# A change to a kernel

A Trainium2 kernel in raw Bass. Each change is traced through the code before it is run; then its result is given, and at the end why.

## The inputs

From the reference program:

~~~python
kernel_name = 'mk_vit_tower_cls_d1_tok_img1024_r4_720e75'
~~~

The reference program's inputs, by name, type and shape:

~~~text
x: float32 [32, 3, 96, 96]
cls_tok: float32 [1, 1, 256]
L0_tok_W: float32 [256, 768]
L0_tok_b: float32 [256]
L0_tok_pos_embd: float32 [1, 36, 256]
L0_attn_Wq: float32 [256, 256]
L0_attn_Wk: float32 [256, 256]
L0_attn_Wv: float32 [256, 256]
L0_attn_Wo: float32 [256, 256]
L0_attn_Wg1: float32 [256, 16]
L0_attn_Wg2: float32 [16, 256]
L0_attn_ln_w: float32 [256]
L0_attn_ln_b: float32 [256]
L0_ffn_gate_weight: float32 [32, 256]
L0_ffn_gate_bias: float32 [32]
L0_ffn_w_gate: float32 [32, 256, 128]
L0_ffn_w_up: float32 [32, 256, 128]
L0_ffn_w_down: float32 [32, 128, 256]
L0_ffn_shared_w_gate: float32 [256, 128]
L0_ffn_shared_w_up: float32 [256, 128]
L0_ffn_shared_w_down: float32 [128, 256]
L0_ffn_anchor_w_gate: float32 [16, 256, 64]
L0_ffn_anchor_w_up: float32 [16, 256, 64]
L0_ffn_anchor_w_down: float32 [16, 64, 256]
~~~

## The kernel

This version passes the check below. Parts that the changes do not touch are left out, as marked.

~~~python
from contextlib import ExitStack
import numpy as np
import concourse.bass as bass
from concourse import mybir
F32 = mybir.dt.float32
I32 = mybir.dt.int32
U32 = mybir.dt.uint32
ALU = mybir.AluOpType
ACT = mybir.ActivationFunctionType
AX = mybir.AxisListType
P = 128
D = 256
KC = D // P
IMAGES, PATCHES = 32, 36
SEQ = PATCHES + 1
TOKENS = IMAGES * SEQ
PC = 3 * 16 * 16 // P
HEADS, HD = 16, 16
TT = 3 * SEQ
TP = 112
TILES = [TT] * (IMAGES // 3) + [IMAGES % 3 * SEQ]
NT = len(TILES)
BLOCKS = [[0, 1, 2, 3], [4, 5, 6, 7], [8, 9, 10]]
BT = 4 * TT
EPS = 1e-5
EXPERTS, GROUPS, TOPK = 32, 4, 6
GE = EXPERTS // GROUPS
ANCHORS = 16
LISTS = EXPERTS + ANCHORS
CHOICES = TOPK + 1
ROUTED_SCALE, ANCHOR_ALPHA = 0.2, 0.1
HIDDEN, ANCHOR_HIDDEN = P, P // 2
UP_COLS, ANCHOR_UP_COLS = KC * 2 * HIDDEN, KC * 2 * ANCHOR_HIDDEN
WX, ANCHOR_WX = UP_COLS + D, ANCHOR_UP_COLS + D
W_COLS = EXPERTS * WX + ANCHORS * ANCHOR_WX
LIST_ROWS = TOKENS
DUMMY_ROW = LISTS * LIST_ROWS
ROW = D + LISTS + 1
ROUTED_TILES = (TOKENS * TOPK + EXPERTS * (P - 1)) // P
ANCHOR_TILES = (TOKENS + ANCHORS * (P - 1)) // P
XT = ROUTED_TILES + ANCHOR_TILES
CH = 4
FILL_ROW = NT * TP
SUM_ROWS = 11 * P
EARLY_COLS = 23276
PIECES = [(0, 4), (4, 8), (8, 10), (10, NT)]
assert FILL_ROW + P <= SUM_ROWS
TABLE_AFTER = 8
BIG = 3.0e38
assert CH == 4 and XT % CH == 0
def cols(t):
    return (t % 4) * TT
def build(nc, pt, wt, posr, brow, wqkv, wo, wg1, wg2, lnwb, gwt, gbias, sgu, sd, wx,
          ident_c, cmask_c, hmask_c, cs_c, before_c, small_c, out):
    with ExitStack() as ctx:
        def sb(name, shape, dt=F32):
            return ctx.enter_context(nc.sbuf_tensor(name, shape, dt))
        def sem(name):
            return ctx.enter_context(nc.semaphore(name))
        W = sb("W", [P, W_COLS])
        taken = [W_COLS - EARLY_COLS]
        late = [taken[0]]
        def early(shape):
            n = int(np.prod(shape))
            v = W[:, taken[0]:taken[0] + n]
            taken[0] += n
            assert taken[0] <= W_COLS
            if len(shape) == 2:
                return v.rearrange("p (a b) -> p a b", b=shape[1])
            if len(shape) == 3:
                return v.rearrange("p (a b c) -> p a b c", b=shape[1], c=shape[2])
            return v
        patches = early([2, PC, BT])
        w_patch = early([PC, D])
# ... lines 75 to 95 left out
        ln_wb = sb("ln_wb", [P, KC, 2])
        w_route = sb("w_route", [P, KC, EXPERTS])
        bias_rt = sb("bias_rt", [P, EXPERTS])
        w_sgu = sb("w_sgu", [P, KC, D])
        w_sd = sb("w_sd", [P, D])
# ... lines 101 to 104 left out
        before = sb("before", [P, P])
# ... lines 106 to 112 left out
        xrow_i = xrow[:, :, :].bitcast(I32)
        x2T = sb("x2T", [P, KC, TOKENS])
        g1T = sb("g1T", [HD, 2, TT])
        e_sb = sb("e_sb", [P, 2 * HEADS * TT])
# ... lines 117 to 120 left out
        nwt_i = nwt[:, :, :].bitcast(I32)
        sig = sb("sig", [P, 4, EXPERTS])
        sc = sb("sc", [P, 4, EXPERTS])
        top8 = sb("top8", [P, 4 * GROUPS, 8])
        gs = sb("gs", [P, 4, 4 * GROUPS])
# ... lines 126 to 139 left out
        table = sb("table", [1, 3, P], I32)
        fresh, dups = (v[:, :, :].rearrange("p k e -> p (k e)") for v in (sig, sc))
        padrow = sb("padrow", [P, ROW])
        padrow_i = padrow[:, :].bitcast(I32)
        at = [0]
        def later(n):
            v = e_sb[:, at[0]:at[0] + n]
            at[0] += n
            assert at[0] <= 2 * HEADS * TT
            return v
        G = later(4 * ROW).rearrange("p (u r) -> p u r", u=4)
        GT = later(2 * D).rearrange("p (u k s) -> p u k s", u=2, k=KC)
        S = later(2 * P).rearrange("p (u s) -> p u s", u=2)
        H = later(2 * P).rearrange("p (u s) -> p u s", u=2)
        HT = later(2 * P).rearrange("p (u s) -> p u s", u=2)
        UPW = sb("UPW", [P, 2, UP_COLS])
        Y = later(4 * D).rearrange("p (u s) -> p u s", u=4)
# ... lines 157 to 161 left out
        B = [ctx.enter_context(nc.psum_tensor(f"B{i}", [P, 512], F32)) for i in range(8)]
        rows_d = nc.dram_tensor("rows_d", [DUMMY_ROW + P, ROW], F32).ap()
        sums_d = [nc.dram_tensor(f"sums{c}_d", [SUM_ROWS, D], F32).ap() for c in range(CH)]
# ... lines 165 to 173 left out
        x2_ok, x2T_ps, x2T_ok = sem("x2_ok"), sem("x2T_ps"), sem("x2T_ok")
        rt_ps, rt_ok, ch_ok, ch_done, rank_ps, slot_ok = (sem("rt_ps"), sem("rt_ok"), sem("ch_ok"), sem("ch_done"), sem("rank_ps"), sem("slot_ok"))
        dchain, ln_ok = sem("dchain"), sem("ln_ok")
        ini, ini_d = sem("ini"), sem("ini_d")
        scat, scat_anchor, empty = sem("scat"), sem("scat_anchor"), sem("empty")
        cols_ok, table_ps, table_ok = sem("cols_ok"), sem("table_ps"), sem("table_ok")
        sgu_ps, ssilu_ok, sh_ok, shT_ps, shT_ok, sd_ps, hs_ok = (
            sem("sgu_ps"), sem("ssilu_ok"), sem("sh_ok"), sem("shT_ps"), sem("shT_ok"), sem("sd_ps"), sem("hs_ok"))
        g_ld = [sem(f"g_ld{u}") for u in range(4)]
        T_ps, gt_ok, U_ps, silu_ok, H_ok, upw_ok, D_ps, Y_ok = (
            sem("T_ps"), sem("gt_ok"), sem("U_ps"), sem("silu_ok"), sem("H_ok"), sem("upw_ok"), sem("D_ps"), sem("Y_ok"))
        added = [sem(f"added{c}") for c in range(CH)]
        meta_ok = sem("meta_ok")
        fin_ld = [(sem(f"fin_ld{q}a"), sem(f"fin_ld{q}b")) for q in range(len(PIECES))]
        fin_ok, fin_pair, out_st = sem("fin_ok"), sem("fin_pair"), sem("out_st")
        block = ctx.enter_context(nc.Block())
        def group_wait(eng, s, n):
            if n > 0:
                eng.wait_ge(s, n)
        def is_anchor(i, anchor):
            return i >= ROUTED_TILES if isinstance(i, int) else anchor
        def groups(eng, body):
            def straight(lo, hi):
                for i in range(lo, hi):
                    body(i, i, i >= ROUTED_TILES)
            def loop(lo, hi, anchor):
                with eng.Fori(lo // 4, hi // 4) as j:
                    for u in range(4):
                        body(4 * j + u, u + 4, anchor)
            last_routed = (ROUTED_TILES - 2) // 4 * 4
            first_anchor = -(-(ROUTED_TILES + 2) // 4) * 4
            straight(0, 4)
            loop(4, last_routed, False)
            straight(last_routed, first_anchor)
            loop(first_anchor, XT - 4, True)
            straight(XT - 4, XT)
        def entry(engine, q, i, top):
            return nc.values_load(table[0:1, q, bass.ds(i, 1)], engines=(engine,), min_val=0, max_val=top,
                                  skip_runtime_bounds_check_because="the table is computed within these bounds")
        def load_chunk(eng, c):
            eng.dma_start(w_patch[:, c, :], wt[:, c, :]).then_inc(chunk[c], 16)
            eng.dma_start(patches[:, 0, c, :], pt[:, c, 0:BT]).then_inc(chunk[c], 16)
        EMBED_BANK = [0, 1, 2, 3]
        EMBED_BANK_LATER = [7, 6, 7, 6]
        def up_bank(t):
            return B[(6 if t < 4 else 4) + t % 2]
        @block.sync
        def _(sp):
            def load_patches(b):
                n = sum(TILES[t] for t in BLOCKS[b])
                sp.dma_start(patches[:, b % 2, :, 0:n], pt[:, :, b * BT:b * BT + n]).then_inc(ld[f"patch{b}"], 16)
            for c in range(0, PC, 2):
                load_chunk(sp, c)
            for dst, src in ((posb, posr), (brow_sb, brow)):
                sp.dma_start(dst[:, :], src).then_inc(ld["first"], 16)
            for dst, src in ((ident, ident_c), (small, small_c)):
                sp.dma_start(dst[:, :], src).then_inc(ld["consts"], 16)
            sp.dma_start(w_qkv[:, :, :], wqkv).then_inc(ld["consts"], 16)
            sp.dma_start(cossin[:, :, :], cs_c).then_inc(ld["consts"], 16)
            for dst, src in ((causal, cmask_c), (hmask, hmask_c), (before, before_c), (w_g2, wg2), (bias_rt, gbias),
                             (w_sd, sd)):
                sp.dma_start(dst[:, :], src).then_inc(ld["rest"], 16)
            for dst, src in ((w_o, wo), (w_g1, wg1), (ln_wb, lnwb), (w_route, gwt), (w_sgu, sgu)):
                sp.dma_start(dst[:, :, :], src).then_inc(ld["rest"], 16)
            load_patches(1)
            sp.wait_ge(ini, 4)
            sp.dma_start(rows_d[0:DUMMY_ROW, :].rearrange("(l r) n -> r l n", r=LIST_ROWS)[0:P, :, :],
                         padrow[:, :].unsqueeze(1).to_broadcast([P, LISTS, ROW])).then_inc(empty, 16)
            sp.dma_start(W[:, 0:late[0]], wx[:, 0:late[0]]).then_inc(ld["lists"], 16)
            for c in range(CH):
                sp.dma_start(sums_d[c].rearrange("(a p) n -> p a n", p=P),
                             padrow[:, 0:D].unsqueeze(1).to_broadcast([P, SUM_ROWS // P, D])).then_inc(ini_d, 16)
            sp.dma_start(rows_d[DUMMY_ROW:DUMMY_ROW + P, :], padrow[:, :]).then_inc(ini_d, 16)
            sp.wait_ge(emb_ps, len(BLOCKS[0]))
            load_patches(2)
            def load_late(part):
                lo, hi = late[part], late[part + 1]
                sp.dma_start(W[:, lo:hi], wx[:, lo:hi]).then_inc(ld[f"late{part}"], 16)
            sp.wait_ge(h_emb, NT)
            load_late(0)
            sp.wait_ge(og_ok, NT)
            load_late(1)
            sp.wait_ge(slot_ok, NT)
            load_late(2)
            sp.wait_ge(scat, 16 * NT * TOPK)
            sp.wait_ge(ini_d, 16 * (CH + 1))
            sp.wait_ge(table_ok, 1)
            def load_rows(i, u, anchor):
                if isinstance(i, int) and i == ROUTED_TILES:
                    sp.wait_ge(scat_anchor, 16 * NT)
                if not isinstance(i, int) or i >= 4:
                    sp.wait_ge(T_ps, i - 3)
                    sp.wait_ge(meta_ok, i - 3)
                else:
                    sp.wait_ge(en_ok, 4 * NT)
                row = entry(mybir.EngineType.SP, 1, i, DUMMY_ROW)
                sp.dma_start(G[:, u % 4, :], rows_d[bass.ds(row, P), :]).then_inc(g_ld[u % 4], 16)
# ... lines 271 to 279 left out
            for q, (lo, hi) in enumerate(PIECES):
                sp.wait_ge(fin_ok, q + 1)
                sp.dma_start(out_v[:, lo:hi, :], h[0:TP, lo:hi, :]).then_inc(out_st, 16)
            sp.wait_ge(out_st, 16 * len(PIECES))
        @block.gpsimd
        def _(pool):
            pool.memset(ones[:, :], 1.0).then_inc(ini, 1)
            pool.memset(padrow[:, 0:ROW - 1], 0.0)
            pool.iota(padrow_i[:, ROW - 1:ROW], pattern=[[0, 1]], base=FILL_ROW, channel_multiplier=1).then_inc(ini, 1)
            pool.memset(xrow[:, :, D + EXPERTS:D + LISTS], ANCHOR_ALPHA)
            pool.iota(xrow_i[:, :, ROW - 1], pattern=[[TP, NT]], base=0, channel_multiplier=1).then_inc(ini, 1)
            pool.memset(h[:, :, :], 0.0).then_inc(ini, 1)
            pool.wait_ge(ini, 4)
            pool.wait_ge(ld["rest"], 16 * 11)
            def split_heads(t):
                n = TILES[t]
                pool.wait_ge(qkT_ok, t + 1)
                if t >= 2:
                    pool.wait_ge(en_ps, 4 * (t - 1))
                for k in range(KC):
                    pool.tensor_tensor(q_heads[:, t % 2, 8 * k:8 * k + 8, 0:n],
                                       qT[:, t % 2, k, 0:n].unsqueeze(1).to_broadcast([P, 8, n]),
                                       hmask[:, :].unsqueeze(2).to_broadcast([P, 8, n]), ALU.mult).then_inc(qh_ok, 1)
            def scatter(t, choices, done):
                n = TILES[t]
                for j in choices:
                    pool.indirect_dma_start(rows_d, bass.IndirectOffsetOnAxis(ap=slot[0:n, t, j:j + 1], axis=0),
                                            xrow[0:n, t, :], None).then_inc(done, 16)
            for b, tiles in enumerate(BLOCKS):
                for t in tiles:
                    split_heads(t)
                if b == 1:
                    pool.wait_ge(empty, 16)
                if b:
                    for t in BLOCKS[b - 1]:
                        pool.wait_ge(slot_ok, t + 1)
                        scatter(t, range(TOPK), scat)
                        scatter(t, [TOPK], scat_anchor)
            for t in BLOCKS[-1]:
                pool.wait_ge(slot_ok, t + 1)
                scatter(t, range(TOPK), scat)
            for t in BLOCKS[-1]:
                scatter(t, [TOPK], scat_anchor)
            def add_rows(i, u, anchor):
                c = u % CH
                pool.wait_ge(Y_ok, i + 1)
                pool.nop(nofuse=True)
                pool.indirect_dma_start(sums_d[c], bass.IndirectOffsetOnAxis(ap=tok[:, c:c + 1], axis=0),
                                        Y[:, c, :], None, compute_op=ALU.add).then_inc(added[c], 16)
            groups(pool, add_rows)
            for q, (lo, hi) in enumerate(PIECES):
                pool.wait_ge(fin_ld[q][1], 16 * 2)
                pool.tensor_tensor(sums[:, 2, lo:hi, :], sums[:, 2, lo:hi, :], sums[:, 3, lo:hi, :],
                                   ALU.add).then_inc(fin_pair, 1)
        @block.tensor
        def _(pe):
            def out_project(t):
                n = TILES[t]
                pe.wait_ge(ynT_ok, t + 1)
                if t >= 2:
                    pe.wait_ge(h2_ok, t - 1)
                for k in range(KC):
                    m = pe.matmul(B[4 + t % 2][0:n, 0:D], ynT[:, t % 2, k, 0:n], w_o[:, k, :],
                                  start=k == 0, stop=k == KC - 1)
                m.then_inc(wo_ps, 1)
            def route(t):
                n, r = TILES[t], t * TT
                pe.wait_ge(x2T_ok, t + 1)
                if t >= 2:
                    pe.wait_ge(rt_ok, t - 1)
                for k in range(KC):
                    m = pe.matmul(B[t % 2][0:n, 0:EXPERTS], x2T[:, k, r:r + n], w_route[:, k, :],
                                  start=k == 0, stop=k == KC - 1)
                m.then_inc(rt_ps, 1)
            def rank(t):
                n, at = TILES[t], t % 4 * P
                pe.wait_ge(ch_ok, t + 1)
                pe.matmul(B[7][0:n, at:at + LISTS], before[0:n, 0:n], chosen[0:n, t % 4, :], start=True, stop=True)
                pe.matmul(B[7][:, at + LISTS:at + 2 * LISTS], ones[0:n, :], chosen[0:n, t % 4, :],
                          start=True, stop=True).then_inc(rank_ps, 1)
            def embed(t, bank):
                n, b = TILES[t], t // 4
                pe.wait_ge(ld[f"patch{b}"], 16)
                for c in range(PC):
                    m = pe.matmul(B[bank][0:n, 0:D], patches[:, b % 2, c, cols(t):cols(t) + n], w_patch[:, c, :],
                                  start=c == 0, stop=c == PC - 1)
                m.then_inc(emb_ps, 1)
            def transpose2(bank, src, n, done):
                for k in range(KC):
                    m = pe.transpose(bank[:, k * TT:k * TT + n], src[0:n, k * P:(k + 1) * P], ident[0:n, 0:n])
                m.then_inc(done, 1)
            def project(t):
                n = TILES[t]
                for ps, lo, hi, done in ((B[4 + t % 2], 0, 2 * D, qk_ps), (B[6 + t % 2], 2 * D, 3 * D, v_ps)):
                    for k in range(KC):
                        m = pe.matmul(ps[0:n, 0:hi - lo], xnT[:, k, cols(t):cols(t) + n], w_qkv[:, k, lo:hi],
                                      start=k == 0, stop=k == KC - 1)
                    m.then_inc(done, 1)
                if t >= 2:
                    pe.wait_ge(gate_ok, t - 1)
                for k in range(KC):
                    m = pe.matmul(B[t % 2][0:HD, D:D + n], w_g1[:, k, :], xnT[:, k, cols(t):cols(t) + n],
                                  start=k == 0, stop=k == KC - 1)
                m.then_inc(g1_ps, 1)
            def gate(t):
                n = TILES[t]
                pe.wait_ge(g1_ok, t + 1)
                if t >= 2:
                    pe.wait_ge(gate_ok, t - 1)
                pe.matmul(B[t % 2][0:n, 0:D], g1T[:, t % 2, 0:n], w_g2[:, :], start=True, stop=True).then_inc(gate_ps, 1)
            def qk_transpose(t):
                n = TILES[t]
                pe.wait_ge(rope_ok, t + 1)
                if t >= 2:
                    pe.wait_ge(qkT_ok, t - 1)
                for k in range(2 * KC):
                    m = pe.transpose(B[2 + t % 2][:, k * TT:k * TT + n], qk[0:n, t % 4, k * P:(k + 1) * P],
                                     ident[0:n, 0:n])
                m.then_inc(qkT_ps, 1)
            def energies(t):
                n = TILES[t]
                for g in range(4):
                    i = 4 * t + g
                    if g % 2 == 0:
                        pe.wait_ge(qh_ok, 2 * t + g // 2 + 1)
                    if i >= 3:
                        pe.wait_ge(en_ok, i - 2)
                    pe.matmul(B[4 + i % 3][0:n, 0:4 * n], kT[:, t % 2, g // 2, 0:n],
                              q_heads[:, t % 2, 4 * g:4 * g + 4, 0:n],
                              start=True, stop=True).then_inc(en_ps, 1)
            def attend(t):
                n = TILES[t]
                pe.wait_ge(en_ok, 4 * t + 4)
                if t >= 2:
                    pe.wait_ge(og_ok, t - 1)
                for hd in range(HEADS):
                    m = pe.matmul(B[t % 2][0:n, hd * HD:(hd + 1) * HD], energy[0:n, t % 2, hd, 0:n],
                                  v_sb[0:n, t % 4, hd * HD:(hd + 1) * HD], start=True, stop=True)
                m.then_inc(av_ps, 1)
            def s_up(t):
                n, r = TILES[t], t * TT
                if t >= 2:
                    pe.wait_ge(sh_ok, t - 1)
                for k in range(KC):
                    m = pe.matmul(up_bank(t)[0:n, 0:D], x2T[:, k, r:r + n], w_sgu[:, k, :],
                                  start=k == 0, stop=k == KC - 1)
                m.then_inc(sgu_ps, 1)
            def s_transpose(t):
                n = TILES[t]
                pe.wait_ge(sh_ok, t + 1)
                if t >= 2:
                    pe.wait_ge(shT_ok, t - 1)
                pe.transpose(B[2 + t % 2][:, 0:n], H[0:n, t % 2, :], ident[0:n, 0:n]).then_inc(shT_ps, 1)
            def s_down(t):
                n = TILES[t]
                pe.wait_ge(shT_ok, t + 1)
                if t >= 2:
                    pe.wait_ge(hs_ok, t - 1)
                pe.matmul(B[t % 2][0:n, 0:D], HT[:, t % 2, 0:n], w_sd[:, :],
                          start=True, stop=True).then_inc(sd_ps, 1)
            for tiles, c in [(BLOCKS[0][:3], c) for c in range(PC)] + [(BLOCKS[0][3:], c) for c in range(PC)]:
                pe.wait_ge(chunk[c], 32)
                for t in tiles:
                    m = pe.matmul(B[EMBED_BANK[t]][0:TILES[t], 0:D], patches[:, 0, c, cols(t):cols(t) + TILES[t]],
                                  w_patch[:, c, :], start=c == 0, stop=c == PC - 1)
                    if c == PC - 1:
                        m.then_inc(emb_ps, 1)
            pe.wait_ge(ld["consts"], 16 * 4)
            pe.wait_ge(ini, 4)
            for b, tiles in enumerate(BLOCKS):
                t0, t1 = tiles[0], tiles[-1] + 1
                for t in tiles:
                    pe.wait_ge(xn_ok, t + 1)
                    if t >= 2:
                        pe.wait_ge(xnT_ok, t - 1)
                    transpose2(B[2 + t % 2], xn[:, t % 4, :], TILES[t], xnT_ps)
                if b == 0:
                    pe.wait_ge(ld["rest"], 16 * 11)
                else:
                    pe.wait_ge(rt_ok, t0)
                for t in tiles:
                    pe.wait_ge(xnT_ok, t + 1)
                    if t >= 2:
                        pe.wait_ge(qk_ok, t - 1)
                        pe.wait_ge(v_ok, t - 1)
                        pe.wait_ge(g1_ok, t - 1)
                    project(t)
                    if t > t0:
                        gate(t - 1)
                    if t == t0 + 2:
                        qk_transpose(t0)
                gate(t1 - 1)
                qk_transpose(t0 + 1)
                if b:
                    pe.wait_ge(v_ok, t1)
                    for t in BLOCKS[b - 1]:
                        rank(t)
                pe.wait_ge(qk_ok, t1)
                pe.wait_ge(v_ok, t1)
                for t in tiles:
                    if t > t0 and t + 1 < t1:
                        qk_transpose(t + 1)
                    energies(t)
                    if t == t0:
                        pe.wait_ge(gate_ok, t1)
                    if t > t0:
                        attend(t - 1)
                following = BLOCKS[b + 1] if b + 1 < len(BLOCKS) else []
                if following:
                    if b:
                        pe.wait_ge(slot_ok, t0)
                    embed(t1, EMBED_BANK_LATER[0])
                attend(t1 - 1)
                if following:
                    embed(t1 + 1, EMBED_BANK_LATER[1])
                else:
                    pe.wait_ge(slot_ok, t0)
                    s_up(0)
                    s_up(1)
                for t in tiles:
                    pe.wait_ge(yn_ok, t + 1)
                    if t >= 2:
                        pe.wait_ge(ynT_ok, t - 1)
                    transpose2(B[2 + t % 2], xn[:, t % 4, :], TILES[t], ynT_ps)
                    if t > t0:
                        out_project(t - 1)
                out_project(t1 - 1)
# ... lines 507 to 509 left out
                if not following:
# ... lines 511 to 519 left out
                    pe.wait_ge(hs_ok, 2)
                for t in tiles:
                    pe.wait_ge(x2_ok, t + 1)
                    if t >= 2:
                        pe.wait_ge(x2T_ok, t - 1)
                    transpose2(B[2 + t % 2], xrow[:, t, :], TILES[t], x2T_ps)
                    if t > t0:
                        route(t - 1)
                route(t1 - 1)
            def table_rows():
                pe.wait_ge(cols_ok, 1)
                for q in range(3):
                    pe.matmul(B[6][0:1, q * P:(q + 1) * P], tcol[:, q:q + 1], ident[:, :], start=True, stop=True)
                pe.matmul(B[6][:, 3 * P:4 * P], ones[:, :], dups[:, :], start=True, stop=True).then_inc(table_ps, 1)
            pe.wait_ge(h2_ok, NT)
            pe.wait_ge(rt_ok, NT)
            s_transpose(2)
            s_transpose(3)
# ... lines 538 to 540 left out
            s_down(3)
            for t in BLOCKS[-1]:
                rank(t)
            for t in range(6, NT):
# ... lines 545 to 559 left out
            def turn_rows(i, u):
                pe.wait_ge(g_ld[u % 4], (i - u % 4) * 4 + 16)
                for k in range(KC):
                    m = pe.transpose(B[u % 2][:, k * P:(k + 1) * P], G[:, u % 4, k * P:(k + 1) * P], ident[:, :])
                m.then_inc(T_ps, 1)
            def up(i, u, anchor):
                pe.wait_ge(gt_ok, i + 1)
                pe.wait_ge(upw_ok, i + 1)
                parts = 1 if anchor else 2
                for m in range(parts):
                    for k in range(KC):
                        at = (k * parts + m) * P
                        mm = pe.matmul(B[2 + u % 2][:, m * P:(m + 1) * P], UPW[:, u % 2, at:at + P], GT[:, u % 2, k, :],
                                       start=k == 0, stop=k == KC - 1)
                mm.then_inc(U_ps, 1)
            def down(i, u, anchor):
                size, at = (ANCHOR_WX, ANCHOR_UP_COLS) if anchor else (WX, UP_COLS)
                e = entry(mybir.EngineType.PE, 0, i, W_COLS - size)
                pe.wait_ge(H_ok, i + 1)
                pe.matmul(B[6 + u % 2][:, 0:D], H[:, u % 2, :], W[:, bass.ds(e, size)][:, at:at + D],
                          start=True, stop=True).then_inc(D_ps, 1)
            def list_tile(i, u, anchor):
                up(i, u, anchor)
                if not isinstance(i, int) or i + 2 < XT:
                    turn_rows(i + 2, u + 2)
                if not isinstance(i, int) or i >= 1:
                    down(i - 1, u - 1, is_anchor(i - 1, anchor))
            turn_rows(0, 0)
            turn_rows(1, 1)
            groups(pe, list_tile)
            down(XT - 1, XT - 1, True)
        @block.scalar
        def _(act):
            for c in range(1, PC, 2):
                load_chunk(act, c)
            def gate_tanh(t):
                n = TILES[t]
                act.wait_ge(gate_ps, t + 1)
                act.activation(gate_th[0:n, t % 4, :], B[t % 2][0:n, 0:D], ACT.Tanh, scale=0.5).then_inc(gate_ok, 1)
            def copy2(dst, bank, n, s, v, done):
                act.wait_ge(s, v)
                act.copy(dst, bank[:, 0:KC * TT].rearrange("p (k t) -> p k t", k=KC)[:, :, 0:n]).then_inc(done, 1)
            def normal(dst, src, t, done):
                n = TILES[t]
                act.activation(dst, src, ACT.Identity, scale=nwt[0:n, 1, t % 4:t % 4 + 1],
                               bias=nwt[0:n, 3, t % 4:t % 4 + 1]).then_inc(done, 1)
            def s_silu(t):
                n = TILES[t]
                act.wait_ge(sgu_ps, t + 1)
                if t >= 2:
                    act.wait_ge(sh_ok, t - 1)
                act.activation(S[0:n, t % 2, :], up_bank(t)[0:n, 0:P], ACT.Silu).then_inc(ssilu_ok, 1)
            def s_copy(t):
                n = TILES[t]
                act.wait_ge(shT_ps, t + 1)
                if t >= 2:
                    act.wait_ge(sd_ps, t - 1)
                act.copy(HT[:, t % 2, 0:n], B[2 + t % 2][:, 0:n]).then_inc(shT_ok, 1)
            def qk_copy(t):
                n = TILES[t]
                act.wait_ge(qkT_ps, t + 1)
                if t >= 2:
                    act.wait_ge(en_ps, 4 * (t - 1))
                act.copy(qT[:, t % 2, :, 0:n], B[2 + t % 2][:, 0:KC * TT]
                         .rearrange("p (k t) -> p k t", k=KC)[:, :, 0:n])
                act.copy(kT[:, t % 2, :, 0:n], B[2 + t % 2][:, KC * TT:2 * KC * TT]
                         .rearrange("p (k t) -> p k t", k=KC)[:, :, 0:n]).then_inc(qkT_ok, 1)
            for b, tiles in enumerate(BLOCKS):
                t0, t1 = tiles[0], tiles[-1] + 1
                def x_copy(t):
                    copy2(xnT[:, :, cols(t):cols(t) + TILES[t]], B[2 + t % 2], TILES[t], xnT_ps, t + 1, xnT_ok)
                act.wait_ge(ln_ok, 3 * b + 1)
                if b:
                    act.wait_ge(ynT_ps, t0)
                for t in tiles:
                    normal(xn[0:TILES[t], t % 4, :], h[0:TILES[t], t, :], t, xn_ok)
                    if t > t0:
                        x_copy(t - 1)
                x_copy(t1 - 1)
                for t in tiles:
                    n = TILES[t]
                    act.wait_ge(qk_ps, t + 1)
                    act.activation(qk[0:n, t % 4, :], B[4 + t % 2][0:n, :], ACT.Silu).then_inc(qk_ok, 1)
                    act.wait_ge(v_ps, t + 1)
                    act.copy(v_sb[0:n, t % 4, :], B[6 + t % 2][0:n, 0:D]).then_inc(v_ok, 1)
                    act.wait_ge(g1_ps, t + 1)
                    if t >= 2:
                        act.wait_ge(gate_ps, t - 1)
                    act.copy(g1T[:, t % 2, 0:n], B[t % 2][0:HD, D:D + n]).then_inc(g1_ok, 1)
                    if t > t0:
                        gate_tanh(t - 1)
                    if t == t0 + 2:
                        qk_copy(t0)
                gate_tanh(t1 - 1)
                for t in tiles[1:]:
                    qk_copy(t)
                def yn_copy(t):
                    n = TILES[t]
                    act.wait_ge(ynT_ps, t + 1)
                    if t >= 2:
                        act.wait_ge(wo_ps, t - 1)
                    for k in range(KC):
                        m = act.activation(ynT[:, t % 2, k, 0:n], B[2 + t % 2][:, k * TT:k * TT + n], ACT.Identity,
                                           scale=ln_wb[:, k, 0:1], bias=ln_wb[:, k, 1:2])
                    m.then_inc(ynT_ok, 1)
                if t1 == NT:
                    s_silu(0)
                    s_silu(1)
                act.wait_ge(ln_ok, 3 * b + 2)
                for t in tiles:
                    normal(xn[0:TILES[t], t % 4, :], xn[0:TILES[t], t % 4, :], t, yn_ok)
                    if t > t0:
                        yn_copy(t - 1)
                yn_copy(t1 - 1)
                def x2_copy(t):
                    n, r = TILES[t], t * TT
                    copy2(x2T[:, :, r:r + n], B[2 + t % 2], n, x2T_ps, t + 1, x2T_ok)
                if t1 == NT:
                    s_copy(0)
                    s_copy(1)
                    s_silu(2)
                    s_silu(3)
                act.wait_ge(ln_ok, 3 * b + 3)
                for t in tiles:
                    normal(xrow[0:TILES[t], t, 0:D], h[0:TILES[t], t, :], t, x2_ok)
                    if t > t0:
                        x2_copy(t - 1)
                x2_copy(t1 - 1)
                for t in tiles:
                    n = TILES[t]
                    act.wait_ge(rt_ps, t + 1)
                    if b:
                        act.wait_ge(ch_done, b)
                    act.activation(sig[0:n, t % 4, :], B[t % 2][0:n, 0:EXPERTS], ACT.Sigmoid).then_inc(rt_ok, 1)
            for t in (2, 3):
                s_copy(t)
            for t in (4, 5):
                s_silu(t)
            for t in range(6, NT):
                s_copy(t - 2)
                s_silu(t)
            s_copy(NT - 2)
            s_copy(NT - 1)
            def list_weights(i, anchor):
                size = ANCHOR_WX if anchor else WX
                return W[:, bass.ds(entry(mybir.EngineType.Activation, 0, i, W_COLS - size), size)]
            def copy_up(weights, u, anchor):
                n = ANCHOR_UP_COLS if anchor else UP_COLS
                act.copy(UPW[:, u % 2, 0:n], weights[:, 0:n]).then_inc(upw_ok, 1)
            def hidden_silu(i, u, anchor):
                n = ANCHOR_HIDDEN if anchor else HIDDEN
                ahead = not isinstance(i, int) or i + 2 < XT
                if ahead:
                    weights = list_weights(i + 2, is_anchor(i + 2, anchor))
                act.wait_ge(U_ps, i + 1)
                act.activation(S[0:n, u % 2, :], B[2 + u % 2][0:n, 0:P], ACT.Silu).then_inc(silu_ok, 1)
                if ahead:
                    copy_up(weights, u + 2, is_anchor(i + 2, anchor))
                if not isinstance(i, int) or i >= 1:
                    weigh(i - 1, u - 1)
            def weigh(i, u):
                act.wait_ge(D_ps, i + 1)
                act.wait_ge(meta_ok, i + 1)
                if not isinstance(i, int) or i >= CH:
                    act.wait_ge(added[u % 4], (i - u % 4) * (16 // CH))
                act.copy(tok[:, u % 4:u % 4 + 1], tok_of[:, bass.ds(i, 1)])
                act.activation(Y[:, u % 4, :], B[6 + u % 2][:, 0:D], ACT.Copy, scale=wcol[:, bass.ds(i, 1)]).then_inc(Y_ok, 1)
            act.wait_ge(ld["lists"], 16)
            for part in range(3):
                act.wait_ge(ld[f"late{part}"], 16)
            act.wait_ge(table_ok, 1)
            copy_up(list_weights(0, False), 0, False)
            copy_up(list_weights(1, False), 1, False)
            groups(act, hidden_silu)
            weigh(XT - 1, XT - 1)
        @block.vector
        def _(dve):
            count, norms = [0], [0]
            def step(ins):
                count[0] += 1
                ins.then_inc(dchain, 1)
                dve.wait_ge(dchain, count[0])
            def stat(src, t, w=0):
                n = TILES[t]
                step(dve.bn_stats(stats[0:n, t % 4, :], src))
                step(dve.bn_aggr(mv[0:n, w, t % 4, :], stats[0:n, t % 4, :]))
            def deviations(k, eps, w=0):
                v, y, a = nwt[:, 0, 0:k], nwt[:, 1, 0:k], nwt[:, 2, 0:k]
                vi, yi = nwt_i[:, 0, 0:k], nwt_i[:, 1, 0:k]
                step(dve.tensor_scalar(v, mv[:, w, 0:k, 1], eps, None, ALU.add))
                step(dve.tensor_scalar(yi, vi, -0.5, float(0x5F3759DF), ALU.mult, ALU.add))
                for _ in range(3):
                    step(dve.scalar_tensor_tensor(a, y, -0.5, y, ALU.mult, ALU.mult))
                    step(dve.tensor_tensor(a, a, v, ALU.mult))
                    step(dve.scalar_tensor_tensor(y, a, 1.5, y, ALU.add, ALU.mult))
                norms[0] += 1
                dve.scalar_tensor_tensor(nwt[:, 3, 0:k], mv[:, w, 0:k, 0], -1.0, y, ALU.mult, ALU.mult).then_inc(ln_ok, 1)
                dve.wait_ge(ln_ok, norms[0])
            def choose(b):
                t0, k, n = BLOCKS[b][0], len(BLOCKS[b]), TT
                t1 = t0 + k
                s, sct = sig[0:n, 0:k, :], sc[0:n, 0:k, :]
                g0, g1, g2, g3 = (gs[0:n, q, 0:GROUPS * k] for q in range(4))
                by_group = sct.rearrange("p k (g e) -> p (k g) e", g=GROUPS)
                pair = [n, k, GROUPS, GROUPS]
                g0_t = g0.rearrange("p (k g) -> p k g", k=k)
                ahead, tie = cmp[0:n, 0, 0:k], cmp[0:n, 1, 0:k]
                dve.wait_ge(rt_ok, t1)
                if t0:
                    dve.wait_ge(rank_ps, t0)
                step(dve.tensor_tensor(sct, s, bias_rt[0:n, :].unsqueeze(1).to_broadcast([n, k, EXPERTS]), ALU.add))
                for g in range(GROUPS * k):
                    m = dve.max(top8[0:n, g, :], by_group[:, g, :])
# ... lines 773 to 792 left out
                step(dve.tensor_scalar(ai[0:n, 0:k], ti[0:n, 0:k, 0], 1, None, ALU.logical_shift_right))
                step(dve.tensor_scalar(idx[0:n, 0:k, TOPK], ai[0:n, 0:k], float(EXPERTS), None, ALU.add))
                for u in range(k):
                    m = dve.tensor_tensor(oh[0:n, u], idx[0:n, u, :].unsqueeze(2).to_broadcast([n, CHOICES, LISTS]),
# ... lines 797 to 800 left out
                dve.wait_ge(ch_ok, t1)
                w = xrow[0:n, t0:t1, D:D + EXPERTS]
                step(dve.tensor_tensor(w, chosen[0:n, 0:k, 0:EXPERTS], s, ALU.mult))
                step(dve.reduce_sum(wsum[0:n, 0, 0:k], w, axis=AX.X))
                step(dve.tensor_scalar(wsum[0:n, 0, 0:k], wsum[0:n, 0, 0:k], 1e-20, None, ALU.add))
                step(dve.reciprocal(wsum[0:n, 1, 0:k], wsum[0:n, 0, 0:k]))
                step(dve.tensor_scalar(wsum[0:n, 1, 0:k], wsum[0:n, 1, 0:k], ROUTED_SCALE, None, ALU.mult))
                dve.tensor_tensor(w, w, wsum[0:n, 1, 0:k].unsqueeze(2).to_broadcast([n, k, EXPERTS]),
                                  ALU.mult).then_inc(ch_done, 1)
                dve.wait_ge(ch_done, b + 1)
            def place(t, t1):
                n, at = TILES[t], t % 4 * P
                dve.wait_ge(rank_ps, t1)
                step(dve.tensor_tensor(rnk[0:n, :], B[7][0:n, at:at + LISTS], base[0:n, :], ALU.add))
                dve.tensor_tensor(base[:, :], base[:, :], B[7][:, at + LISTS:at + 2 * LISTS], ALU.add)
                step(dve.tensor_tensor(prod[0:n], oh[0:n, t % 4], rnk[0:n, :].unsqueeze(1).to_broadcast([n, CHOICES, LISTS]),
                                       ALU.mult))
                step(dve.reduce_sum(slot_f[0:n, :], prod[0:n], axis=AX.X))
                dve.tensor_copy(slot[0:n, t, :], slot_f[0:n, :]).then_inc(slot_ok, 1)
                dve.wait_ge(slot_ok, t + 1)
            def embedded(t, bank):
                n = TILES[t]
                dve.wait_ge(emb_ps, t + 1)
                dve.tensor_tensor(h[0:n, t, :], B[bank][0:n, 0:D], posb[0:n, :], ALU.add).then_inc(h_emb, 1)
                dve.wait_ge(h_emb, t + 1)
            def rope(t):
# ... lines 827 to 832 left out
                def tab(i, lo, hi):
                    return cossin[0:n, i, lo:hi].unsqueeze(1).to_broadcast([n, 2 * HEADS, hi - lo])
                dve.tensor_tensor(a, q, tab(0, 0, HD), ALU.mult)
                dve.tensor_tensor(r_[:, :, 0:half], q[:, :, half:HD], tab(1, 0, half), ALU.mult)
# ... lines 837 to 839 left out
            def mask_energy(t):
                n = TILES[t]
                if t >= 2:
                    dve.wait_ge(av_ps, t - 1)
                for g in range(4):
                    i = 4 * t + g
                    dve.wait_ge(en_ps, i + 1)
                    dve.tensor_tensor(energy[0:n, t % 2, 4 * g:4 * g + 4, 0:n],
                                      B[4 + i % 3][0:n, 0:4 * n].rearrange("p (h t) -> p h t", h=4),
                                      causal[0:n, 0:n].unsqueeze(1).to_broadcast([n, 4, n]),
                                      ALU.mult).then_inc(en_ok, 1)
            def apply_gate(t):
                n = TILES[t]
                dve.wait_ge(av_ps, t + 1)
                dve.wait_ge(gate_ok, t + 1)
                dve.scalar_tensor_tensor(xn[0:n, t % 4, :], gate_th[0:n, t % 4, :], 1.0,
                                         B[t % 2][0:n, 0:D], ALU.add, ALU.mult).then_inc(og_ok, 1)
                dve.wait_ge(og_ok, t + 1)
                stat(xn[0:n, t % 4, :], t)
            def s_mult(t):
                n = TILES[t]
                dve.wait_ge(ssilu_ok, t + 1)
                if t >= 2:
                    dve.wait_ge(shT_ps, t - 1)
                dve.tensor_tensor(H[0:n, t % 2, :], S[0:n, t % 2, :], up_bank(t)[0:n, P:2 * P],
                                  ALU.mult).then_inc(sh_ok, 1)
            def s_add(t):
                n = TILES[t]
                dve.wait_ge(sd_ps, t + 1)
                dve.tensor_tensor(h[0:n, t, :], B[t % 2][0:n, 0:D], h[0:n, t, :], ALU.add).then_inc(hs_ok, 1)
# ... lines 870 to 872 left out
            step(dve.tensor_tensor(posb[:, :], posb[:, :], brow_sb[:, :], ALU.add))
            for t in BLOCKS[0]:
                embedded(t, EMBED_BANK[t % 4])
                stat(h[0:TILES[t], t, :], t)
            deviations(len(BLOCKS[0]), EPS)
            dve.wait_ge(ld["consts"], 16 * 4)
            step(dve.tensor_copy(base[:, :], base0))
            dve.wait_ge(ld["rest"], 16 * 11)
            for b, tiles in enumerate(BLOCKS):
                t0, t1 = tiles[0], tiles[-1] + 1
                if b:
                    choose(b - 1)
                for t in tiles:
                    rope(t)
                before_this = list(BLOCKS[b - 1]) if b else []
                for t in tiles:
                    mask_energy(t)
                    if before_this:
                        place(before_this.pop(0), t0)
                    if t > t0:
                        apply_gate(t - 1)
                for t in before_this:
                    place(t, t0)
                apply_gate(t1 - 1)
                dve.wait_ge(xn_ok, t1)
                deviations(len(tiles), 4 * EPS)
                following = BLOCKS[b + 1] if b + 1 < len(BLOCKS) else []
                for t in following[:2]:
                    embedded(t, EMBED_BANK_LATER[t % 4])
                    stat(h[0:TILES[t], t, :], t, 1)
                if not following:
                    s_mult(0)
                    s_mult(1)
                for t in tiles:
                    n = TILES[t]
                    dve.wait_ge(wo_ps, t + 1)
# ... lines 909 to 911 left out
                dve.wait_ge(yn_ok, t1)
                deviations(len(tiles), EPS)
                for t in following[2:]:
                    embedded(t, EMBED_BANK_LATER[t % 4])
# ... lines 916 to 921 left out
                if following:
                    dve.wait_ge(x2_ok, t1)
                    deviations(len(following), EPS, 1)
            def shared(t):
                s_mult(t)
                s_add(t - 2)
            choose(len(BLOCKS) - 1)
            for t in BLOCKS[-1]:
                place(t, NT)
                if t < BLOCKS[-1][-1]:
                    shared(t - BLOCKS[-1][0] + 4)
            counts, tiles_of, ends, starts, mine, t5 = (tabf[:, q, :] for q in range(6))
            list_c, row_c, weight_c, start_c, over_c, base_c, used_c, dup_c = (tcol[:, q:q + 1] for q in range(8))
# ... lines 935 to 937 left out
            step(dve.tensor_copy(tiles_of, cnt_i[:, :]))
            dve.tensor_tensor_scan(ends[:, 0:EXPERTS], ones[:, 0:EXPERTS], tiles_of[:, 0:EXPERTS], 0.0, ALU.mult, ALU.add)
            step(dve.tensor_tensor_scan(ends[:, EXPERTS:LISTS], ones[:, 0:ANCHORS], tiles_of[:, EXPERTS:LISTS],
                                        float(ROUTED_TILES), ALU.mult, ALU.add))
            step(dve.tensor_tensor(starts, ends, tiles_of, ALU.subtract))
# ... lines 943 to 970 left out
            def take_rows(i, v):
                dyn = not isinstance(i, int)
                dve.wait_ge(T_ps, i + 1)
                if dyn or i >= 2:
                    dve.wait_ge(U_ps, i - 1)
                dve.tensor_copy(GT[:, v % 2, :, :].rearrange("p k s -> p (k s)"), B[v % 2][:, 0:D]).then_inc(gt_ok, 1)
                at = entry(mybir.EngineType.DVE, 2, i, ROW - 1)
                dve.tensor_tensor(wcol[:, bass.ds(i, 1)], G[:, v % 4, bass.ds(at, 1)], fresh[:, bass.ds(i, 1)], ALU.mult)
                dve.tensor_copy(tok_of[:, bass.ds(i, 1)], G_i[:, v % 4, ROW - 1:ROW]).then_inc(meta_ok, 1)
            def hidden(i, u, anchor):
                dve.wait_ge(silu_ok, i + 1)
                if anchor:
                    if isinstance(i, int) and i < ROUTED_TILES + 2:
                        dve.memset(H[ANCHOR_HIDDEN:P, u % 2, :], 0.0)
                    n = ANCHOR_HIDDEN
                    ups = B[2 + u % 2][n:2 * n, 0:P]
                else:
                    n = HIDDEN
                    ups = B[2 + u % 2][:, P:2 * P]
# ... lines 990 to 995 left out
            def add_sums(q, c):
                lo, hi = PIECES[q]
                return dve.tensor_tensor(h[0:TP, lo:hi, :], h[0:TP, lo:hi, :], sums[:, c, lo:hi, :], ALU.add)
            for q in range(len(PIECES)):
                dve.wait_ge(fin_ld[q][0], 16 * 2)
                step(add_sums(q, 0))
# ... lines 1002 to 1004 left out
def host_layout(a):
    f = {k: np.asarray(v) for k, v in a.items()}
    def chunks(m):
        return m.reshape(-1, P, m.shape[-1]).transpose(1, 0, 2)
    x = f["x"].reshape(IMAGES, 3, 6, 16, 6, 16).transpose(1, 3, 5, 0, 2, 4).reshape(PC * P, IMAGES, PATCHES)
    patches = np.zeros((PC * P, IMAGES, SEQ), x.dtype)
# ... lines 1011 to 1015 left out
    def lists(gate, up, down):
        n, _, hidden = gate.shape
        both = np.stack([m.reshape(n, KC, P, hidden).transpose(2, 0, 1, 3) for m in (gate, up)], 3)
        w = np.zeros((P, n, 2 * KC * hidden + D), gate.dtype)
        w[:, :, 0:2 * KC * hidden] = both.reshape(P, n, 2 * KC * hidden)
        w[0:hidden, :, 2 * KC * hidden:] = down.transpose(1, 0, 2)
        return w.reshape(P, -1)
    wx = np.concatenate([lists(f["L0_ffn_w_gate"], f["L0_ffn_w_up"], f["L0_ffn_w_down"]),
                         lists(f["L0_ffn_anchor_w_gate"], f["L0_ffn_anchor_w_up"], f["L0_ffn_anchor_w_down"])], 1)
    return dict(
        pt=chunks(patches.reshape(PC * P, TOKENS)), wt=chunks(f["L0_tok_W"].T),
        posr=np.tile(pos, (3, 1)), brow=np.tile(bias, (3, 1)),
        wqkv=chunks(np.concatenate([wq, wk, wv], 1)), wo=chunks(f["L0_attn_Wo"]), wg1=chunks(f["L0_attn_Wg1"]),
        wg2=f["L0_attn_Wg2"], lnwb=chunks(np.stack([f["L0_attn_ln_w"], f["L0_attn_ln_b"]], 1)),
        gwt=chunks(f["L0_ffn_gate_weight"].T), gbias=np.tile(f["L0_ffn_gate_bias"], (P, 1)),
        sgu=chunks(np.concatenate([f["L0_ffn_shared_w_gate"], f["L0_ffn_shared_w_up"]], 1)),
        sd=f["L0_ffn_shared_w_down"], wx=wx)
def constants():
# ... lines 1034 to 1041 left out
    before = np.triu(np.ones((P, P), np.float32), 1)
# ... lines 1043 to 1046 left out
    small[:, 2 * LISTS + 16] = np.arange(P)
    small[:, 2 * LISTS + 17:3 * LISTS + 17] = [e * WX if e < EXPERTS else EXPERTS * WX + (e - EXPERTS) * ANCHOR_WX
                                               for e in range(LISTS)]
    return dict(ident_c=np.eye(P, dtype=np.float32), cmask_c=causal, hmask_c=hmask, cs_c=cs.astype(np.float32),
                before_c=before, small_c=small)
def kernel(**inputs):
# ... lines 1053 to 1056 left out
    for name, a in {**host_layout(inputs), **constants()}.items():
        a = np.ascontiguousarray(a)
        arrays[f"in_{name}"] = a
        args[name] = nc.dram_tensor(f"in_{name}", a.shape, mybir.dt.from_np(a.dtype), kind="ExternalInput").ap()
    out = nc.dram_tensor("out_h", (FILL_ROW, D), F32, kind="ExternalOutput").ap()
    build(nc, **args, out=out)
    r = run_bass_kernel_spmd(nc, [arrays], core_ids=[0])
    rows = r.results[0]["out_h"].reshape(NT, TP, D)[:, :TT].reshape(NT * TT, D)
    return rows[:TOKENS].reshape(IMAGES, SEQ, D)
~~~

## The check

Each version is built for the chip and then run in the instruction-level simulator with its race detector on. The run must end, and the outputs must be finite and agree with the reference within bounds. A version can fail by a data race, a semaphore race, a deadlock, NaN or inf, wrong values, a read of memory that it has not written, or a refusal by the build. The simulator fills memory that was never written with NaN and refuses most reads of bytes that still belong to an earlier tile. The race detector takes semaphore waits and drains, with what follows from them, as order. Queue order serves between TensorE's matmuls and transposes, except in the row-tile case below; on another engine it does not order a compute instruction's write after an earlier compute instruction's read, whatever the distance. It also counts as data races, when nothing orders them, two engines on one PSUM bank and 32-partition quadrant, reads included; two matmuls from different row tiles of one tiling mode into one bank and quadrant; and two Pool instructions in which different Q7 cores both read or both write the same 16 partitions, the cores being counted from each operand's start partition. A wait on an engine's compute instruction covers its earlier compute instructions. Most reads of SBUF or PSUM bytes last written under another tensor's name are refused, padding included.

## Change 1, to the kernel above

~~~diff
--- before.py
+++ after.py
@@ -217,6 +217,9 @@
         EMBED_BANK_LATER = [7, 6, 7, 6]
         def up_bank(t):
             return B[(6 if t < 4 else 4) + t % 2]
+        def logits(t):
+            at = t % 4 * EXPERTS
+            return B[0][0:TILES[t], at:at + EXPERTS]
         @block.sync
         def _(sp):
             def load_patches(b):
@@ -345,10 +348,8 @@
             def route(t):
                 n, r = TILES[t], t * TT
                 pe.wait_ge(x2T_ok, t + 1)
-                if t >= 2:
-                    pe.wait_ge(rt_ok, t - 1)
                 for k in range(KC):
-                    m = pe.matmul(B[t % 2][0:n, 0:EXPERTS], x2T[:, k, r:r + n], w_route[:, k, :],
+                    m = pe.matmul(logits(t), x2T[:, k, r:r + n], w_route[:, k, :],
                                   start=k == 0, stop=k == KC - 1)
                 m.then_inc(rt_ps, 1)
             def rank(t):
@@ -377,6 +378,8 @@
                     m.then_inc(done, 1)
                 if t >= 2:
                     pe.wait_ge(gate_ok, t - 1)
+                if t == BLOCKS[t // 4][0] and t:
+                    pe.wait_ge(rt_ok, t)
                 for k in range(KC):
                     m = pe.matmul(B[t % 2][0:HD, D:D + n], w_g1[:, k, :], xnT[:, k, cols(t):cols(t) + n],
                                   start=k == 0, stop=k == KC - 1)
@@ -455,8 +458,6 @@
                     transpose2(B[2 + t % 2], xn[:, t % 4, :], TILES[t], xnT_ps)
                 if b == 0:
                     pe.wait_ge(ld["rest"], 16 * 11)
-                else:
-                    pe.wait_ge(rt_ok, t0)
                 for t in tiles:
                     pe.wait_ge(xnT_ok, t + 1)
                     if t >= 2:
@@ -624,6 +625,12 @@
                          .rearrange("p (k t) -> p k t", k=KC)[:, :, 0:n])
                 act.copy(kT[:, t % 2, :, 0:n], B[2 + t % 2][:, KC * TT:2 * KC * TT]
                          .rearrange("p (k t) -> p k t", k=KC)[:, :, 0:n]).then_inc(qkT_ok, 1)
+            def scores(b):
+                if b:
+                    act.wait_ge(ch_done, b)
+                act.wait_ge(rt_ps, BLOCKS[b][-1] + 1)
+                for t in BLOCKS[b]:
+                    act.activation(sig[0:TILES[t], t % 4, :], logits(t), ACT.Sigmoid).then_inc(rt_ok, 1)
             for b, tiles in enumerate(BLOCKS):
                 t0, t1 = tiles[0], tiles[-1] + 1
                 def x_copy(t):
@@ -636,6 +643,8 @@
                     if t > t0:
                         x_copy(t - 1)
                 x_copy(t1 - 1)
+                if b:
+                    scores(b - 1)
                 for t in tiles:
                     n = TILES[t]
                     act.wait_ge(qk_ps, t + 1)
@@ -685,12 +694,7 @@
                     if t > t0:
                         x2_copy(t - 1)
                 x2_copy(t1 - 1)
-                for t in tiles:
-                    n = TILES[t]
-                    act.wait_ge(rt_ps, t + 1)
-                    if b:
-                        act.wait_ge(ch_done, b)
-                    act.activation(sig[0:n, t % 4, :], B[t % 2][0:n, 0:EXPERTS], ACT.Sigmoid).then_inc(rt_ok, 1)
+            scores(len(BLOCKS) - 1)
             for t in (2, 3):
                 s_copy(t)
             for t in (4, 5):
~~~

### Trace

1. The hunks in order.
 - `logits(t)` is added: B[0], rows 0:TILES[t], columns t%4*32 to +32.
 - `route` loses `pe.wait_ge(rt_ok, t - 1)` and writes `logits(t)` instead of `B[t % 2][0:n, 0:EXPERTS]`.
 - `project` gains `pe.wait_ge(rt_ok, t)` for t = 4 and t = 8, just before the g1 matmuls.
 - The PE block loop loses `pe.wait_ge(rt_ok, t0)` ahead of the projections.
 - ACT gains `scores(b)`: waits on ch_done and rt_ps, then one Sigmoid per tile into sig, rt_ok +1 each.
 - ACT calls `scores(b - 1)` after the last `x_copy` of blocks 1 and 2.
 - The old Sigmoid loop at the end of each block goes; `scores(2)` follows the block loop.

2. Shapes and legality. TILES is ten of 111 and one of 74. Slots for t = 0..3 are columns 0:32, 32:64, 64:96, 96:128; t = 4..7 and 8..10 reuse them. Every matmul output is 32 fp32 columns inside one 2 KiB bank, fp32 out. ACT reads PSUM and writes SBUF, as before. `logits` is defined in `build` and is visible to both engine bodies; `scores` is defined before the loop that uses it. Legal.

3. Do four groups in B[0] spoil each other through `start`? `start=k == 0` on route(1) clears the bank's written bits in all quadrants, including those of tile 0's columns. The Trainium skill's PSUM page says only bits are cleared, not data, and that trouble needs two groups open at once. Here route(0) issues k = 0 and k = 1 before route(1) issues anything, and PSUM writes land in issue order on this engine. Each group's second matmul follows its own first directly, so it finds its bits set. No partial sum is lost; tile 0's logits remain readable. Columns are disjoint, so no later tile overwrites an earlier one of the block.

4. May route(t) now write B[0] while an earlier Sigmoid reads it? In block 0 the Sigmoids wait `act.wait_ge(rt_ps, BLOCKS[b][-1] + 1)`, which is 4, so all four routes have finished before the first read. In block 1, rt_ps must reach 8, in block 2 it must reach 11. A read therefore never overlaps a route of its own block, and dropping the in-block rt_ok wait is sound. It would also have been a deadlock had the wait stayed: route(2) would need rt_ok 1, which now comes only after rt_ps 4.

5. Who last touches B[0] before the routes of block 0? attend(0) and attend(2) write it and `apply_gate` reads it on DVE. DVE finishes apply_gate for all tiles of the block, then runs `deviations(len(tiles), 4 * EPS)`; ACT waits ln_ok 3b+2, raises yn_ok; PE waits yn_ok and later x2_ok before transposing and routing. Tile 1 formerly went to B[1], so its move to B[0] must be covered by the same chain; it is, since the chain covers every apply_gate of the block. In block 2, the shared path also uses B[0] through s_down(0) and s_add(0). The printed `pe.wait_ge(hs_ok, 2)` stands before the routing loop and covers both adds. Part of that path is left out, but this wait is printed.

6. Who touches B[0] after the routes, before the delayed Sigmoids? For block 0: PE next does transpose2 for tiles 4..7, into B[2], B[3]. project(4) writes B[4] for qk, B[6] for v, then B[0][0:16, 256:367] for g1. That last write shares bank and quadrant 0 with the pending Sigmoid reads. Before it: `if t == BLOCKS[t // 4][0] and t`, with 4//4 = 1 and BLOCKS[1][0] = 4, gives `pe.wait_ge(rt_ok, 4)`. All four Sigmoids are done. project(5)'s g1 goes to B[1], later than that wait; gate(4) into B[0] is later too. Block 1 to 2: t = 8, 8//4 = 2, BLOCKS[2][0] = 8, wait 8. The delayed embed tiles use banks 7 and 6. For block 2, PE waits `pe.wait_ge(rt_ok, NT)` before s_transpose(2) and the remaining s_down. DVE's s_add(2) onward needs sd_ps from those s_down, and comes after choose(2), which waits rt_ok 11. No PSUM conflict found.

7. Was the removed `pe.wait_ge(rt_ok, t0)` ordering anything besides the logits? It stood before project(t0), whose first writes go to B[4] and B[6]. B[4]'s last out_project result is read by DVE before h2 statistics, ln_ok 3b+3 and x2_ok, on which PE has waited. B[6] and B[7] held embeddings of tiles 4..7; DVE's `embedded` precedes `deviations(len(following), EPS, 1)`, whose ln_ok 4 releases ACT's normals, and PE waits `xn_ok`. For B[2] and B[3], the last x2_copy is covered because route(3) waited x2T_ok 4. B[1] had a Sigmoid reader before; now its last earlier reader is apply_gate, covered by yn_ok. Nothing is uncovered.

8. Does the new ACT position deadlock? ACT in block 1: ln_ok 4, ynT_ps 4, normals 4..7, x_copies 4..7. The copies need xnT_ps up to 8, which PE issues wholly before project(4). Then scores(0): rt_ps 4 was raised earlier, b = 0 has no ch_done wait. rt_ok reaches 4; PE's g1 and DVE's choose(0) go on. ln_ok 4 comes from DVE's fourth `deviations` call, which precedes choose(0) in program order and needs x2_ok 4, not rt_ok. DVE blocked in choose(0) owes ACT nothing before scores(0). Block 2: scores(1) waits ch_done 1, raised by choose(0) back in block 1; choose(1) waits rt_ok 8. After the loop: scores(2) waits ch_done 2 from choose(1), and rt_ps 11, whose routes need x2_copies already issued. The following s_copy(2) needs s_transpose(2), which PE issues after rt_ok 11. No cycle.

9. sig reuse. scores(1) overwrites sig slots 0..3 read by choose(0). The last printed read is `w = chosen * s`, before ch_done 1. scores(2) waits ch_done 2. choose(0) reads 111 rows of four slots, all written. choose(2) reads 111 rows of slot 2, where tile 10 fills 74; the rest hold tile 6's scores from scores(1), same tensor name, finite. Some of choose is left out, but ch_done is on its final printed instruction and the order of uses is unchanged.

10. Semaphores. rt_ok is raised only by ACT, one per tile in order, total 11; rt_ps only by PE. Thresholds 4, 8, 11 are single-producer counts, so no different increments can meet a wait.

11. nwt and xn overwrites: DVE's next `deviations` in block 1 waits xn_ok 8, unaffected by the Sigmoids' later place. ACT's normals in block 1 write xn after ynT_ps 4. Closed.

12. Weighing. The riskiest new access is the g1 matmul of project(4) and project(8) into B[0] beside pending Sigmoid reads; `pe.wait_ge(rt_ok, t)` closes it. The packed accumulation groups close sequentially. No fault is found, and the forecast is that the version passes.

Verdict before the run: it passes the check (chance of passing: 93 in 100).

### Result

The version passed the check.

## Why change 1 passed

A near version failed with a data race:

~~~text
PsumBankConflict: PSUM bank conflict (core 0): Activation READ(B0) and the earlier PE WRITE(B0) both use PSUM bank 0, partitions 0-31, and nothing orders them: the earlier instruction is PE instruction #543 and engine Activation is only synchronized with PE instructions through #541.
Prior Instruction I-1759 :  PE Matmult out=[dt.float32@B0_set+32:[[512, 111], [1, 32]]] in=[dt.float32@w_route_set+32:[[64, 128], [1, 32]], dt.float32@x2T_set+2183:[[2368, 128], [1, 111]]] start_tensor_calc=False stop_tensor_calc=True tile_size=(128, 128) tile_position=(0, 0)  update:S[rt_ps]++1
[cut]
~~~

From that version to this one:

~~~diff
--- before.py
+++ after.py
@@ -629,6 +629,6 @@
                 if b:
                     act.wait_ge(ch_done, b)
+                act.wait_ge(rt_ps, BLOCKS[b][-1] + 1)
                 for t in BLOCKS[b]:
-                    act.wait_ge(rt_ps, t + 1)
                     act.activation(sig[0:TILES[t], t % 4, :], logits(t), ACT.Sigmoid).then_inc(rt_ok, 1)
             for b, tiles in enumerate(BLOCKS):
~~~

`logits(t)` puts every tile of a block in B[0], so the easiest break is a Sigmoid reading one tile's columns while `route` still writes the next tile's. `act.wait_ge(rt_ps, BLOCKS[b][-1] + 1)` prevents this: every route of the block completes before its first Sigmoid.

The near version waited `rt_ps, t + 1` inside the loop. Its message names a Matmult to `B0_set+32`, the slot of t%4 = 1, reading `x2T_set+2183`. That is 1184 + 999 with 999 = 9 × 111, so it is `route(9)`, k = 1. The reader is likely the Sigmoid of tile 8: the message has Activation synchronized only through #541, while the write is #543. The columns differ, but the rule, from the check and the message, is bank and 32-partition quadrant; the Trainium skill's PSUM page says the same.

The conflict appears in block 2, where `scores(len(BLOCKS) - 1)` follows `x2_copy` at once. In blocks 0 and 1 the delayed `scores(b - 1)` comes after x_copies whose `xnT_ps` increments PE issues behind all those routes.

In the other direction, `pe.wait_ge(rt_ok, t)` in `project` keeps the g1 write to B[0] behind the Sigmoids. A version without it was not run.

The trace in hindsight. The forecast was right. Step 4 decided it: `rt_ps` must reach 4, 8 and 11 before the first Sigmoid of each block, which is what the near version lacked. The closing step ranks the g1 write in `project` as riskiest; the near run shows the Sigmoid side failing, a place step 4 had closed. Steps 5, 7 and 9 lean partly on left-out lines: the shared path, the reads after `wo_ps`, and the middle of `choose`. The pass settles those doubts for the simulator's check, not for the chip.

To carry over. When outputs that alternated between PSUM banks are packed into one bank and the writes of the group do not wait for the reads of its earlier tiles, check that the reader waits for the last write of the whole group rather than its own tile's, and that the next writer of that bank waits for the last read.
